# A change to a kernel

A Trainium2 kernel in raw Bass. Each change is traced through the code before it is run; then its result is given, and at the end why.

## The inputs

The reference program's inputs, by name, type and shape:

~~~text
L0_attn_x: float32 [1, 2048, 256]
L0_attn_w_qkv: float32 [256, 768]
L0_attn_w_o: float32 [256, 256]
L0_ffn_ln_w: float32 [256]
L0_ffn_ff_ln_w: float32 [256]
L0_ffn_wq: float32 [256, 2048]
L0_ffn_wk: float32 [256, 512]
L0_ffn_wv: float32 [256, 512]
L0_ffn_wo: float32 [2048, 256]
L0_ffn_gate_w: float32 [256, 8]
L0_ffn_w1: float32 [8, 256, 896]
L0_ffn_w3: float32 [8, 256, 896]
L0_ffn_w2: float32 [8, 896, 256]
~~~

## The kernel

This version passes the check below. Parts that the changes do not touch are left out, as marked.

~~~python
from contextlib import ExitStack
import concourse.bass as bass
import numpy as np
from concourse import mybir
F32 = mybir.dt.float32
F32R = mybir.dt.float32r
BF16 = mybir.dt.bfloat16
ALU = mybir.AluOpType
ACT = mybir.ActivationFunctionType
AX = mybir.AxisListType
P = 128
T = 2048
D = 256
DK = D // P
NT = T // P
CH = 512
NC = T // CH
TPC = CH // P
EPS = 1e-5
NEG = -1e38
HA, HDA = 16, 16
SCALE_A = 1.0 / float(np.sqrt(HDA))
HPT = P // HDA
UA = 2 * D // P
HB, KVB, HDB = 16, 4, 128
SCALE_B = 1.0 / float(np.sqrt(HDB))
REP = HB // KVB
# ... lines 28 to 32 left out
def wait_apart(eng, sem, value, passed):
    eng.wait_ge(sem, value + 1)
    eng.sem_inc(passed, 1)
class Chain:
    def __init__(self, eng, sem, passed, base=0):
        self.eng, self.sem, self.passed, self.base, self.n = eng, sem, passed, base, 0
    def link(self, ins):
        ins.then_inc(self.sem, 1)
        self.n += 1
        wait_apart(self.eng, self.sem, self.base + self.n, self.passed)
class Core:
    def __init__(self, nc, root):
# ... lines 45 to 53 stand in the diff
        self.closed = []
    def keep(self, name, shape, dt=F32):
        return self.root.enter_context(self.nc.sbuf_tensor(name, shape, dt))
    def scratch(self, name, shape, dt=F32):
        return self.nc.dram_tensor(name, shape, dt, kind="Internal").ap()
def phase_sbuf(nc, stack):
    def sb(name, shape, dt=F32):
        return stack.enter_context(nc.sbuf_tensor(name, shape, dt))
    return sb
def raw(ap):
    return ap.bitcast(F32)
def three_products(nc, out, w_hi, w_lo, x_hi, x_lo, first, last):
    nc.tensor.matmul(out, w_hi, x_hi, start=first, stop=False, skip_group_check=True)
    nc.tensor.matmul(out, w_lo, x_hi, start=False, stop=False, skip_group_check=True)
    return nc.tensor.matmul(out, w_hi, x_lo, start=False, stop=last, skip_group_check=True)
def root(core, act, out, var, asked, asked_at, answered):
    act.wait_ge(asked, asked_at + 1)
    core.nc.scalar.activation(out, var, ACT.Sqrt, bias=core.eps[:]).then_inc(answered, 1)
def layer_norm_stats(nc, chain, core, src, answered, answer):
    for t in range(TPC):
        last = nc.vector.bn_stats(core.stats[:, t, :], src(t))
    chain.link(last)
    for t in range(TPC):
        last = nc.vector.bn_aggr(core.mv[:, t, :], core.stats[:, t, :])
# ... lines 78 to 82 left out
        last = nc.vector.bn_stats(core.stats[:, t, :], src(t))
    chain.link(last)
    for t in range(TPC):
        last = nc.vector.bn_aggr(core.mv[:, t, :], core.stats[:, t, :])
# ... lines 87 to 91 left out
def phase_norm(core, tag, mode, hT, gate=None, load=None):
# ... lines 93 to 95 left out
    with ExitStack() as st:
# ... lines 97 to 111 left out
        with nc.Block() as block:
# ... lines 113 to 121 left out
            def _(dve):
# ... lines 123 to 126 left out
                with dve.Fori(0, NC) as c:
                    chain = Chain(dve, chained, core.passed, c * CHAIN)
                    src = core.R if mode == "rms" else core.X
# ... lines 130 to 214 left out
        ps = st.enter_context(nc.psum_tensor("ps_pa", [P, 2, 2, CH], F32))
# ... lines 216 to 219 left out
        stored = [core.sem(f"pa_stored{i}") for i in range(2)]
# ... lines 221 to 294 left out
def phase_attention_a(core, V_all, O_all):
    nc = core.nc
    SR = 4 * HDA
    VW = 32
    NB = 3
# ... lines 300 to 317 left out
        ps = st.enter_context(nc.psum_tensor("ps_aa", [P, 2, 2, CH], F32))
        pm = st.enter_context(nc.psum_tensor("pm_aa", [P, 2, CH], F32))
        po = st.enter_context(nc.psum_tensor("po_aa", [P, CH], F32))
        pt = st.enter_context(nc.psum_tensor("pt_aa", [P, CH], F32))
# ... lines 322 to 327 left out
        scored, exped, valued = core.sem("aa_scored"), core.sem("aa_exped"), core.sem("aa_valued")
        o_copied, o_T, o_summed, o_done = core.sem("aa_o_copied"), core.sem("aa_o_T"), core.sem("aa_o_summed"), core.sem("aa_o_done")
        chained = core.sem("aa_chained")
        def steps(eng, step, peel=0):
# ... lines 332 to 510 left out
                    def finish(i):
                        th = t[0]
                        dve.wait_ge(o_T, th * NC + i + 2)
                        wait(dve, o_done, th * NC + i)
                        src = pt[:, :].rearrange("p (t g v) -> p t v g", t=TPC, v=VW)[:, :, 0:HDA + 1, :]
                        nc.vector.tensor_reduce(osum[:], src, axis=AX.X, op=ALU.add).then_inc(o_summed, 1)
                        dve.wait_ge(o_summed, th * NC + i + 2)
                        nc.vector.reciprocal(orec[:], osum[:, :, HDA:HDA + 1]).then_inc(chained, 1)
                        dve.wait_ge(chained, th * NC + i + 2)
                        nc.vector.tensor_tensor(O_all[:, i * TPC:(i + 1) * TPC, bass.ds(th * HDA, HDA)],
                                                osum[:, :, 0:HDA], orec[:].broadcast_to([P, TPC, HDA]),
                                                ALU.mult).then_inc(o_done, 1)
# ... lines 523 to 543 left out
def phase_output_a(core, O_all, woa_in):
    nc = core.nc
    with ExitStack() as st:
# ... lines 547 to 556 left out
        pt = st.enter_context(nc.psum_tensor("pt_oa", [P, 2, CH], F32))
        py = st.enter_context(nc.psum_tensor("py_oa", [P, 2, CH], F32))
        w_loaded, w_high, w_split = core.sem("oa_w_loaded"), core.sem("oa_w_high"), core.sem("oa_w_split")
        turned, hi_done, lo_done = core.sem("oa_turned"), core.sem("oa_hi"), core.sem("oa_lo")
        y_done, y_out, chained = core.sem("oa_y_done"), core.sem("oa_y_out"), core.sem("oa_chained")
        rooted = core.sem("oa_rooted")
        with nc.Block() as block:
# ... lines 564 to 605 left out
            def _(dve):
# ... lines 607 to 609 left out
                def low(t):
                    dve.wait_ge(hi_done, t + 2)
                    nc.vector.tensor_tensor(ot_lo[:, t % 2, :, :],
                                            pt[:, t % 2, 0:D].rearrange("p (k t) -> p k t", k=DK),
                                            ot_hi[:, t % 2, :, :], ALU.subtract).then_inc(lo_done, 1)
                low(0)
                for t in range(NT):
                    if t + 1 < NT:
                        low(t + 1)
# ... lines 619 to 624 left out
                    ins = nc.vector.tensor_scalar(yn[:], y, mv[:, 0:1], rs[:], ALU.subtract, ALU.mult)
                    ins.then_inc(y_out, 1)
                    dve.wait_ge(y_out, t + 2)
                    chain.link(nc.vector.tensor_tensor(core.X[:, t, :], core.X[:, t, :], yn[:], ALU.add))
def phase_project_b(core, hT, wq_in, wkv_in, cos_in, sin_in):
    nc = core.nc
    hT_hi, hT_lo = hT
# ... lines 632 to 637 stand in the diff
        w_hi = sb("wb_hi", [P, DK, NWC], F32R)
        w_lo = sb("wb_lo", [P, DK, NWC], F32R)
        cos = sb("cos_b", [P, T])
        sin = sb("sin_b", [P, T])
        sw = sb("sw_b", [P, 2, CH])
# ... lines 643 to 645 left out
        v_hi = sb("v_hi_b", [P, 2, KVB * HDB], F32R)
        v_lo = sb("v_lo_b", [P, 2, KVB * HDB], F32R)
        ps = st.enter_context(nc.psum_tensor("ps_pb", [P, 4, CH], F32))
# ... lines 649 to 653 left out
        stored = [core.sem(f"pb_stored{i}") for i in range(2)]
        v_done, v_high, v_low = core.sem("pb_v_done"), core.sem("pb_v_high"), core.sem("pb_v_low")
        v_stored = [core.sem(f"pb_v_stored{i}") for i in range(2)]
        WT = NWC // CH
        pieces = [(dk, w) for dk in range(DK) for w in range(WT)]
        with nc.Block() as block:
            @block.sync
            def _(sp):
# ... lines 662 to 665 left out
                    if n >= 2:
                        sp.wait_ge(w_low, n)
                    sp.dma_start(w_raw[:, n % 2, :, :], wq_in[:, dk, w * 4:(w + 1) * 4, :]).then_inc(loaded[n % 2], 16)
                with sp.Fori(0, NC) as c:
                    for h in range(NH):
# ... lines 671 to 684 stand in the diff
                with pe.Fori(0, NC) as c:
                    for h in range(NH):
                        if h >= 4:
                            pe.wait_ge(cos_done, c * NH + h - 3 + 1)
                            pe.wait_ge(swapped, c * NH + h - 3 + 1)
                        else:
                            pe.wait_ge(cos_done, c * NH + 1)
                            pe.wait_ge(swapped, c * NH + 1)
                        for dk in range(DK):
                            last = three_products(
                                nc, ps[:, h % 4, :], w_hi[:, dk, h * P:(h + 1) * P], w_lo[:, dk, h * P:(h + 1) * P],
                                hT_hi[:, dk, bass.ds(c * CH, CH)], hT_lo[:, dk, bass.ds(c * CH, CH)],
                                dk == 0, dk == DK - 1)
                        last.then_inc(projected, 1)
                pe.wait_ge(cos_done, NC * NH + 1)
                pe.wait_ge(swapped, NC * NH + 1)
# ... lines 701 to 710 left out
            def _(act):
                for n, (dk, w) in enumerate(pieces):
                    act.wait_ge(loaded[n % 2], (n // 2 + 1) * 16 + 1)
                    nc.scalar.activation(w_hi[:, dk, w * CH:(w + 1) * CH],
                                         w_raw[:, n % 2, :, :].rearrange("p a b -> p (a b)"), ACT.Copy).then_inc(w_high, 1)
                with act.Fori(0, NC) as c:
                    for h in range(NH):
                        act.wait_ge(projected, c * NH + h + 2)
                        if h >= 2:
                            act.wait_ge(sin_done, c * NH + h)
                        else:
                            act.wait_ge(sin_done, c * NH + 1)
                        nc.scalar.activation(sw[0:HALF, h % 2, :], ps[HALF:P, h % 4, :], ACT.Copy)
                        nc.scalar.activation(sw[HALF:P, h % 2, :], ps[0:HALF, h % 4, :], ACT.Copy).then_inc(swapped, 1)
# ... lines 725 to 731 stand in the diff
                pool.wait_ge(tab_loaded, 33)
                with pool.Fori(0, NC) as c:
                    for h in range(NH):
                        if h >= 2:
                            pool.wait_ge(r_done, c * NH + h)
                        else:
                            pool.wait_ge(r_done, c * NH + 1)
                        wait_apart(pool, swapped, c * NH + h + 1, core.passed)
                        nc.gpsimd.tensor_tensor(ts[:, h % 2, :], sw[:, h % 2, :], sin[:, bass.ds(c * CH, CH)],
                                                ALU.mult).then_inc(sin_done, 1)
            @block.vector
            def _(dve):
                for n, (dk, w) in enumerate(pieces):
                    dve.wait_ge(w_high, n + 2)
                    nc.vector.tensor_tensor(w_lo[:, dk, w * CH:(w + 1) * CH],
                                            w_raw[:, n % 2, :, :].rearrange("p a b -> p (a b)"),
                                            w_hi[:, dk, w * CH:(w + 1) * CH], ALU.subtract).then_inc(w_low, 1)
                dve.wait_ge(tab_loaded, 33)
                with dve.Fori(0, NC) as c:
                    def cosine(h):
                        dve.wait_ge(swapped, c * NH + h + 2)
                        nc.vector.tensor_tensor(tc[:, h % 2, :], ps[:, h % 4, :], cos[:, bass.ds(c * CH, CH)],
                                                ALU.mult).then_inc(cos_done, 1)
                    dve.wait_ge(r_done, c * NH + 1)
                    cosine(0)
                    for h in range(NH):
                        if h + 1 < NH:
                            dve.wait_ge(r_done, c * NH + h + 1)
# ... lines 760 to 775 stand in the diff
    nc = core.nc
    LEAD = 3
    slots = [TPC * (i + 1) + 1 for i in range(NC)]
    slot0 = [sum(slots[:i]) for i in range(NC)]
    SLOTS = sum(slots)
    tiles0 = [TPC * sum(j + 1 for j in range(i)) for i in range(NC)]
    TILES = TPC * sum(j + 1 for j in range(NC))
    parts = [1, 1, 2, 2]
    part0 = [TPC * sum(parts[:i]) for i in range(NC)]
    PARTS = TPC * sum(parts)
    with ExitStack() as st:
        sb = phase_sbuf(nc, st)
        k_raw = sb("k_raw", [P, T])
        k_hi = sb("k_hi", [P, T], F32R)
        k_lo = sb("k_lo", [P, T], F32R)
        v_hi = sb("v_hi", [P, NT, HDB], F32R)
        v_lo = sb("v_lo", [P, NT, HDB], F32R)
        q_raw = sb("q_raw", [P, 2, CH])
        q_hi = sb("q_hi", [P, 2, CH], F32R)
        q_lo = sb("q_lo", [P, 2, CH], F32R)
        p = sb("p_b", [P, 2, TPC, T])
        pT_hi = sb("pT_hi", [P, 3, CH], F32R)
        pT_lo = sb("pT_lo", [P, 3, CH], F32R)
        mx = sb("mx_b", [P, 4, 2])
        bias = sb("bias_b", [P, 2, TPC])
        rsum = sb("rsum_b", [P, 2, TPC])
        rrec = sb("rrec_b", [P, TPC])
        diag = sb("diag_b", [P, TPC, P])
        r_sb = sb("r_sb_b", [P, CH])
        o_sb = sb("o_sb_b", [P, 2, CH])
# ... lines 806 to 812 stand in the diff
        turned, high, low, valued = (core.sem(f"ab_{n}") for n in ("turned", "high", "low", "valued"))
        inverted, diagonal, spread, spread_out = (core.sem(f"ab_{n}") for n in ("inverted", "diagonal", "spread", "spread_out"))
# ... lines 815 to 821 stand in the diff
            turned_to = 0
            for r in range(TPC):
# ... lines 824 to 830 stand in the diff
                    if turned_to < tiles:
# ... lines 832 to 903 stand in the diff
                            pe.wait_ge(exped, h * NT + (i + 1) * TPC + 1)
                        if n < 3:
                            pe.wait_ge(spread_out, h * NC + 1)
                        elif kt < 3:
                            pe.wait_ge(spread_out, h * NC + i + 1)
                        g = max(0, kt - i * TPC)
                        for r in range(g, TPC):
                            last = nc.tensor.transpose(pt[:, n % 3, r * P:(r + 1) * P],
                                                       p[:, i % 2, r, kt * P:(kt + 1) * P], core.ident[:])
# ... lines 913 to 927 stand in the diff
                        pe.wait_ge(diagonal, h * NC + i + 2)
# ... lines 929 to 981 stand in the diff
                        act.wait_ge(o_ready, h * NC + i + 1)
                        nc.scalar.activation(r_sb[:], pt[:, (slot0[i] + TPC * (i + 1)) % 3, :],
                                             ACT.Copy).then_inc(spread_out, 1)
                    def store(i):
# ... lines 986 to 1067 stand in the diff
        sb = phase_sbuf(nc, st)
        wo = sb("wob", [P, HB, D])
        wo_hi = sb("wob_hi", [P, HB, D], F32R)
        wo_lo = sb("wob_lo", [P, HB, D], F32R)
        o_raw = [sb(f"o_raw{i}", [P, HB, P]) for i in range(2)]
        o_hi = [sb(f"o_hi{i}", [P, HB, P], F32R) for i in range(2)]
        o_lo = [sb(f"o_lo{i}", [P, HB, P], F32R) for i in range(2)]
        py = st.enter_context(nc.psum_tensor("py_ob", [P, 2, CH], F32))
# ... lines 1076 to 1078 left out
        with nc.Block() as block:
            @block.sync
            def _(sp):
                core.open_semaphores(sp)
                sp.dma_start(wo[:], wob_in).then_inc(w_loaded, 16)
                with sp.Fori(0, NT // 2) as j:
                    for i in range(2):
                        sp.wait_ge(lo_done, (2 * j + i - 1 if i == 1 else 2 * j) + 1)
                        sp.dma_start(o_raw[i][:], core.o_b[:, :, bass.ds((2 * j + i) * P, P)]).then_inc(loaded[i], 16)
# ... lines 1088 to 1120 left out
def phase_experts(core, hT, gates, w13_in, w2_in):
# ... lines 1122 to 1124 left out
    with ExitStack() as st:
# ... lines 1126 to 1137 left out
        py = st.enter_context(nc.psum_tensor("py_e", [P, 4, CH], F32))
        loaded, high, low = core.sem("e_loaded"), core.sem("e_w_high"), core.sem("e_w_low")
# ... lines 1140 to 1218 left out
def phase_route(core, gates, tri_in):
    nc = core.nc
    with ExitStack() as st:
# ... lines 1222 to 1229 left out
        loaded, chained, shifted, exped = (core.sem(f"rt_{n}") for n in ("loaded", "chained", "shifted", "exped"))
# ... lines 1231 to 1263 left out
def phase_final(core, out):
    nc = core.nc
    with ExitStack() as st:
        sb = phase_sbuf(nc, st)
        yn = sb("yn_f", [P, TPC, D])
        rooted, stored, chained = core.sem("f_rooted"), core.sem("f_stored"), core.sem("f_chained")
        with nc.Block() as block:
# ... lines 1271 to 1275 left out
            def _(dve):
                for c in range(NC):
                    chain = Chain(dve, chained, core.passed, 5 * c)
                    layer_norm_stats(nc, chain, core, lambda t: core.R[:, c * TPC + t, :], rooted, c + 1)
                    for t in range(TPC):
                        last = nc.vector.tensor_scalar(yn[:, t, :], core.R[:, c * TPC + t, :], core.mv[:, t, 0:1],
                                                       core.rstd[:, t, :], ALU.subtract, ALU.mult)
                    chain.link(last)
                    Xc = core.X[:, c * TPC:(c + 1) * TPC, :]
                    ins = nc.vector.tensor_tensor(Xc, Xc, yn[:], ALU.add)
                    chain.link(ins)
            @block.sync
            def _(sp):
                core.open_semaphores(sp)
                for c in range(NC):
                    sp.wait_ge(chained, 5 * (c + 1) + 1)
                    sp.dma_start(out[:, c * TPC:(c + 1) * TPC, :], core.X[:, c * TPC:(c + 1) * TPC, :]).then_inc(stored, 16)
                sp.wait_ge(stored, NC * 16 + 1)
def program(nc, x, ident, identb, maskq, maskt, wcol, cos_a, sin_a, cos_b, sin_b, wa, woa, wqkv, wob,
            gate, tri, w13, w2, out, stop=99, dbg=None):
# ... lines 1296 to 1304 stand in the diff
        core.ident = core.keep("ident", [P, P])
        core.identb = core.keep("identb", [P, P], BF16)
        core.ones = core.keep("ones", [P, P])
        core.eps = core.keep("eps", [P, 1])
        core.maskq = core.keep("maskq", [P, P], BF16)
        core.maskt = core.keep("maskt", [P, 3 * P + CH], BF16)
        core.wcol = core.keep("wcol", [P, 3, DK])
        core.stats = core.keep("stats", [P, TPC, 6])
        core.mv = core.keep("mv", [P, TPC, 2])
        core.rstd = core.keep("rstd", [P, TPC, 1])
        core.logits = core.keep("logits", [P, NT, NE])
        gates = core.keep("gates", [P, NT, NE])
        gate_w = core.keep("gate_w", [P, DK, NE])
        def load(sp, loaded):
            for dst, src in ((core.X, x), (core.ident, ident), (core.identb, identb), (core.maskq, maskq),
                             (core.maskt, maskt), (core.wcol, wcol), (gate_w, gate)):
                sp.dma_start(dst[:], src).then_inc(loaded, 16)
# ... lines 1322 to 1347 left out
def shape_constants():
    f = np.float32
    pos = np.arange(T, dtype=f)
    half = HDA // 2
# ... lines 1352 to 1361 left out
    maskq = np.where(i[None, :] > i[:, None], NEG, 0.0).astype(bf)
# ... lines 1363 to 1366 left out
    return dict(ident=np.eye(P, dtype=f), identb=np.eye(P, dtype=f).astype(bf), maskq=maskq, maskt=maskt,
                cos_a=cos_a, sin_a=sin_a, cos_b=cos_b, sin_b=sin_b, tri=np.ascontiguousarray(tri))
def layouts(i):
    def rows(w):
# ... lines 1371 to 1405 left out
~~~

## The check

Each version is built for the chip and then run in the instruction-level simulator with its race detector on. The run must end, and the outputs must be finite and agree with the reference within bounds. A version can fail by a data race, a semaphore race, a deadlock, NaN or inf, wrong values, a read of memory that it has not written, or a refusal by the build. The simulator fills memory that was never written with NaN and refuses most reads of bytes that still belong to an earlier tile. The race detector takes semaphore waits and drains, with what follows from them, as order. Queue order serves between TensorE's matmuls and transposes, except in the row-tile case below; on another engine it does not order a compute instruction's write after an earlier compute instruction's read, whatever the distance. It also counts as data races, when nothing orders them, two engines on one PSUM bank and 32-partition quadrant, reads included; two matmuls from different row tiles of one tiling mode into one bank and quadrant; and two Pool instructions in which different Q7 cores both read or both write the same 16 partitions, the cores being counted from each operand's start partition. A wait on an engine's compute instruction covers its earlier compute instructions. Most reads of SBUF or PSUM bytes last written under another tensor's name are refused, padding included.

## Change 1, to the kernel above

~~~diff
--- before.py
+++ after.py
@@ -45,9 +45,11 @@
         self.nc, self.root = nc, root
         self.closed = []
         self.passed = self.sem("passed")
-    def sem(self, name):
-        self.closed.append(self.root.enter_context(self.nc.semaphore(name)))
-        return self.closed[-1]
+    def sem(self, name, plain=False):
+        s = self.root.enter_context(self.nc.semaphore(name))
+        if not plain:
+            self.closed.append(s)
+        return s
     def open_semaphores(self, eng):
         for s in self.closed:
             eng.sem_inc(s, 1)
@@ -632,6 +634,9 @@
     NH = HB + KVB
     HALF = P // 2
     NWC = (HB + 2 * KVB) * HDB
+    def stores_before(h):
+        return sum(2 if k in (HB - 1, NH - 1) else 1 for k in range(h % 2, h, 2))
+    STORES = [stores_before(NH), stores_before(NH + 1)]
     with ExitStack() as st:
         sb = phase_sbuf(nc, st)
         w_raw = sb("wb_raw", [P, 2, 4, P])
@@ -671,14 +676,19 @@
                         sp.wait_ge(r_done, c * NH + h + 2)
                         dst = core.q_b[h] if h < HB else core.k_b[h - HB]
                         sp.dma_start(dst[:, bass.ds(c * CH, CH)], r[:, h % 2, :]).then_inc(stored[h % 2], 16)
+                        if h in (HB - 1, NH - 1):
+                            dst = core.q_b[HB] if h < HB else core.k_b[KVB]
+                            sp.dma_start(dst[:, bass.ds(c * CH, CH)], r[:, h % 2, :]).then_inc(stored[h % 2], 16)
                 for t in range(NT):
                     for part, buf, done in ((0, v_hi, v_high), (1, v_lo, v_low)):
                         sp.wait_ge(done, t + 2)
-                        sp.dma_start(core.v_b[:, part, :, t, :].rearrange("g p d -> p g d"),
+                        sp.dma_start(core.v_b[0:KVB, part, :, t, :].rearrange("g p d -> p g d"),
                                      raw(buf[:, t % 2, :]).rearrange("p (g d) -> p g d", g=KVB)).then_inc(v_stored[t % 2], 16)
+                        sp.dma_start(core.v_b[KVB, part, :, t, :],
+                                     raw(buf[:, t % 2, (KVB - 1) * HDB:])).then_inc(v_stored[t % 2], 16)
                 for i in range(2):
-                    sp.wait_ge(stored[i], NH // 2 * NC * 16 + 1)
-                    sp.wait_ge(v_stored[i], NT // 2 * 32 + 1)
+                    sp.wait_ge(stored[i], STORES[i] * NC * 16 + 1)
+                    sp.wait_ge(v_stored[i], NT // 2 * 64 + 1)
             @block.tensor
             def _(pe):
                 pe.wait_ge(w_low, len(pieces) + 1)
@@ -725,7 +735,7 @@
                 for t in range(NT):
                     act.wait_ge(v_done, t + 2)
                     if t >= 2:
-                        act.wait_ge(v_stored[t % 2], (t // 2) * 32 + 1)
+                        act.wait_ge(v_stored[t % 2], (t // 2) * 64 + 1)
                     nc.scalar.activation(v_hi[:, t % 2, :], ps[:, t % 2, :], ACT.Copy).then_inc(v_high, 1)
             @block.gpsimd
             def _(pool):
@@ -760,16 +770,13 @@
                             cosine(h + 1)
                         dve.wait_ge(sin_done, c * NH + h + 2)
                         dve.wait_ge(cos_done, c * NH + h + 2)
-                        if h >= 2:
-                            dve.wait_ge(stored[h % 2], c * (NH // 2 * 16) + (h // 2) * 16 + 1)
-                        else:
-                            dve.wait_ge(stored[h % 2], c * (NH // 2 * 16) + 1)
+                        dve.wait_ge(stored[h % 2], c * (STORES[h % 2] * 16) + stores_before(h) * 16 + 1)
                         nc.vector.tensor_tensor(r[:, h % 2, :], tc[:, h % 2, :], ts[:, h % 2, :],
                                                 ALU.add).then_inc(r_done, 1)
                 for t in range(NT):
                     dve.wait_ge(v_high, t + 2)
                     if t >= 2:
-                        dve.wait_ge(v_stored[t % 2], (t // 2) * 32 + 1)
+                        dve.wait_ge(v_stored[t % 2], (t // 2) * 64 + 1)
                     nc.vector.tensor_tensor(v_lo[:, t % 2, :], ps[:, t % 2, :], v_hi[:, t % 2, :],
                                             ALU.subtract).then_inc(v_low, 1)
 def phase_attention_b(core):
@@ -806,7 +813,8 @@
         ps = st.enter_context(nc.psum_tensor("ps_ab", [P, T], F32))
         pt = st.enter_context(nc.psum_tensor("pt_ab", [P, 3, CH], F32))
         po = st.enter_context(nc.psum_tensor("po_ab", [P, CH], F32))
-        k_loaded, v_loaded = core.sem("ab_k_loaded"), core.sem("ab_v_loaded")
+        k_loaded = core.sem("ab_k_loaded")
+        v_loaded = [core.sem(f"ab_v_loaded{i}", plain=True) for i in range(2)]
         q_loaded = [core.sem(f"ab_q_loaded{i}") for i in range(2)]
         k_high, k_low, q_high, q_low = (core.sem(f"ab_{n}") for n in ("k_high", "k_low", "q_high", "q_low"))
         scored, maxed, biased, exped = (core.sem(f"ab_{n}") for n in ("scored", "maxed", "biased", "exped"))
@@ -815,7 +823,6 @@
         o_ready = core.sem("ab_o_ready")
         o_stored = [core.sem(f"ab_o_stored{i}") for i in range(2)]
         def beside(i):
-            rows = range(TPC) if i < NC else ()
             tiles = TPC * i
             early = 1 if i == 1 else 0
             order = [("row", 0)] * early
@@ -824,7 +831,9 @@
                 while turned_to < min(tiles, r * i + LEAD):
                     order.append(("turn", turned_to))
                     turned_to += 1
-                if r in rows and r >= early:
+                if i == NC:
+                    order.append(("keys", r))
+                if r >= early:
                     order.append(("row", r))
                 for k in range(r * i, (r + 1) * i):
                     order.append(("product", k))
@@ -832,72 +841,94 @@
                         order.append(("turn", turned_to))
                         turned_to += 1
             return order
-        def heads(eng, group, head):
+        def heads(eng, head):
             with eng.Fori(0, KVB) as g:
-                group(g)
-                with eng.Fori(0, REP) as hh:
-                    head(g, g * REP + hh)
+                with eng.Fori(0, REP - 1) as hh:
+                    head(g, g * REP + hh, False)
+                head(g, g * REP + REP - 1, True)
         with nc.Block() as block:
             @block.sync
             def _(sp):
                 core.open_semaphores(sp)
-                def group(g):
-                    sp.wait_ge(k_low, g + 1)
-                    sp.dma_start(k_raw[:], core.k_b[bass.ds(g, 1), :, :].rearrange("a p t -> (a p) t")).then_inc(k_loaded, 16)
-                    sp.wait_ge(valued, g * (REP * TILES) + 1)
-                    for part, buf in ((0, v_hi), (1, v_lo)):
-                        sp.dma_start(raw(buf[:]), core.v_b[bass.ds(g, 1), part, :, :, :].rearrange("a p t d -> (a p) t d")).then_inc(v_loaded, 16)
-                def head(g, h):
-                    for i in range(NC):
-                        if i >= 2:
-                            sp.wait_ge(q_low, h * NC + i)
-                        else:
-                            sp.wait_ge(q_low, h * NC + 1)
-                        src = core.q_b[bass.ds(h, 1), :, i * CH:(i + 1) * CH].rearrange("a p t -> (a p) t")
-                        sp.dma_start(q_raw[:, i % 2, :], src).then_inc(q_loaded[i % 2], 16)
-                heads(sp, group, head)
+                def load_keys(g):
+                    src = core.k_b[bass.ds(g, 1), :, :].rearrange("a p t -> (a p) t")
+                    sp.dma_start(k_raw[:], src).then_inc(k_loaded, 16)
+                def load_queries(h, i):
+                    src = core.q_b[bass.ds(h, 1), :, i * CH:(i + 1) * CH].rearrange("a p t -> (a p) t")
+                    sp.dma_start(q_raw[:, i % 2, :], src).then_inc(q_loaded[i % 2], 16)
+                def head(g, h, last):
+                    for i in range(1, NC):
+                        sp.wait_ge(q_low, h * NC + i)
+                        load_queries(h, i)
+                    if last:
+                        sp.wait_ge(k_low, (g + 1) * NC + 1)
+                        load_keys(g + 1)
+                    sp.wait_ge(q_low, h * NC + NC)
+                    load_queries(h + 1, 0)
+                load_keys(0)
+                load_queries(0, 0)
+                heads(sp, head)
+                sp.wait_ge(q_low, HB * NC + 1)
+                load_queries(HB, 1)
+                sp.wait_ge(k_loaded, (KVB + 1) * 16 + 1)
                 for i in range(2):
+                    sp.wait_ge(q_loaded[i], (HB * NC // 2 + 1) * 16 + 1)
                     sp.wait_ge(o_stored[i], HB * NC // 2 * 16 + 1)
             @block.gpsimd
             def _(pool):
-                def head(g, h):
+                def load_values(g, half):
+                    t0 = half * NT // 2
+                    for part, buf in ((0, v_hi), (1, v_lo)):
+                        src = core.v_b[bass.ds(g, 1), part, :, t0:t0 + NT // 2, :].rearrange("a p t d -> (a p) t d")
+                        pool.dma_start(raw(buf[:, t0:t0 + NT // 2, :]), src).then_inc(v_loaded[half], 16)
+                def head(g, h, last):
                     for i in range(NC):
+                        if last and i == NC - 1:
+                            pool.wait_ge(valued, h * TILES + tiles0[i] + NT // 2 + 1)
+                            load_values(g + 1, 0)
                         pool.wait_ge(spread, h * NC + i + 1)
                         wait_apart(pool, inverted, h * NC + i + 1, core.passed)
                         for r in range(TPC):
-                            last = nc.gpsimd.tensor_scalar(diag[:, r, :], core.ident[:], rrec[:, r:r + 1], None, ALU.mult)
-                        last.then_inc(diagonal, 1)
-                heads(pool, lambda g: None, head)
+                            ins = nc.gpsimd.tensor_scalar(diag[:, r, :], core.ident[:], rrec[:, r:r + 1], None, ALU.mult)
+                        ins.then_inc(diagonal, 1)
+                    if last:
+                        pool.wait_ge(valued, (h + 1) * TILES + 1)
+                        load_values(g + 1, 1)
+                load_values(0, 0)
+                load_values(0, 1)
+                heads(pool, head)
+                for half in range(2):
+                    pool.wait_ge(v_loaded[half], (KVB + 1) * 32)
             @block.tensor
             def _(pe):
-                def group(g):
-                    wait_apart(pe, k_low, g + 1, core.passed)
-                def head(g, h):
-                    def row(i, r):
-                        if r == 0:
-                            pe.wait_ge(q_low, h * NC + i + 2)
-                        before = h * NT + i * TPC
-                        if i == 0:
+                def row(g, h, i, r):
+                    if r == 0:
+                        pe.wait_ge(q_low, h * NC + i + 2)
+                        pe.wait_ge(k_low, g * NC + i + 2)
+                    before = h * NT + i * TPC
+                    if i == 0:
+                        if not isinstance(h, int):
                             pe.wait_ge(exped, before + 1)
-                        elif i == 1:
-                            pe.wait_ge(exped, (before - TPC + 2 * r + 2 if r < 2 else before + r - 1) + 1)
-                        else:
-                            pe.wait_ge(exped, before + r + 1)
-                        b0 = r * CH if i == 0 else (r % 2) * 2 * CH if i == 1 else 0
-                        for c in range(i + 1):
-                            w = CH if c < i else (r + 1) * P
-                            wide = max(w, 2 * P)
-                            out = ps[:, b0 + c * CH:b0 + c * CH + wide]
-                            last = three_products(nc, out, q_hi[:, i % 2, r * P:(r + 1) * P],
-                                                  q_lo[:, i % 2, r * P:(r + 1) * P],
-                                                  k_hi[:, c * CH:c * CH + wide], k_lo[:, c * CH:c * CH + wide],
-                                                  True, c < i)
-                            if c == i:
-                                e = b0 + c * CH + w
-                                last = nc.tensor.matmul(ps[:, e - P:e], core.identb[:], core.maskq[:],
-                                                        start=False, stop=True, skip_group_check=True)
-                            if c == i or (i >= 2 and c == 1):
-                                last.then_inc(scored, 1)
+                    elif i == 1:
+                        pe.wait_ge(exped, (before - TPC + 2 * r + 2 if r < 2 else before + r - 1) + 1)
+                    else:
+                        pe.wait_ge(exped, before + r + 1)
+                    b0 = r * CH if i == 0 else (r % 2) * 2 * CH if i == 1 else 0
+                    for c in range(i + 1):
+                        w = CH if c < i else (r + 1) * P
+                        wide = max(w, 2 * P)
+                        out = ps[:, b0 + c * CH:b0 + c * CH + wide]
+                        last = three_products(nc, out, q_hi[:, i % 2, r * P:(r + 1) * P],
+                                              q_lo[:, i % 2, r * P:(r + 1) * P],
+                                              k_hi[:, c * CH:c * CH + wide], k_lo[:, c * CH:c * CH + wide],
+                                              True, c < i)
+                        if c == i:
+                            e = b0 + c * CH + w
+                            last = nc.tensor.matmul(ps[:, e - P:e], core.identb[:], core.maskq[:],
+                                                    start=False, stop=True, skip_group_check=True)
+                        if c == i or (i >= 2 and c == 1):
+                            last.then_inc(scored, 1)
+                def head(g, h, last):
                     def turn(i, kt):
                         n = slot0[i] + kt
                         if kt == 0:
@@ -913,15 +944,15 @@
                         last.then_inc(turned, 1)
                     def product(i, kt):
                         n = tiles0[i] + kt
-                        g = max(0, kt - i * TPC)
+                        m = max(0, kt - i * TPC)
                         pe.wait_ge(low, h * TILES + n + 2)
                         pe.wait_ge(high, h * TILES + n + 2)
-                        if i == 0 and kt == 0:
-                            pe.wait_ge(v_loaded, (g0 + 1) * 32 + 1)
+                        if kt == NT // 2 * (i // 2) and i in (0, 2):
+                            pe.wait_ge(v_loaded[i // 2], (g + 1) * 32)
                         if kt == 0:
                             pe.wait_ge(o_ready, h * NC + i + 1)
-                        last = three_products(nc, po[:, g * P:], v_hi[:, kt, :], v_lo[:, kt, :],
-                                              pT_hi[:, n % 3, g * P:], pT_lo[:, n % 3, g * P:],
+                        last = three_products(nc, po[:, m * P:], v_hi[:, kt, :], v_lo[:, kt, :],
+                                              pT_hi[:, n % 3, m * P:], pT_lo[:, n % 3, m * P:],
                                               kt == 0, kt == TPC * (i + 1) - 1)
                         last.then_inc(valued, 1)
                     def finish(i):
@@ -929,53 +960,53 @@
                         n = slot0[i] + TPC * (i + 1)
                         nc.tensor.matmul(pt[:, n % 3, :], core.ones[:], diag[:].rearrange("p r q -> p (r q)"),
                                          start=True, stop=True, skip_group_check=True).then_inc(spread, 1)
-                    g0 = g
-                    for i in range(NC + 1):
+                    for i in range(1, NC + 1):
                         for what, n in beside(i):
-                            if what == "row":
-                                row(i, n)
+                            if what == "row" and i < NC:
+                                row(g, h, i, n)
+                            elif what == "row":
+                                row(g + last, h + 1, 0, n)
                             elif what == "turn":
                                 turn(i - 1, n)
-                            else:
+                            elif what == "product":
                                 product(i - 1, n)
-                        if i >= 1:
-                            finish(i - 1)
-                heads(pe, group, head)
+                        finish(i - 1)
+                for r in range(TPC):
+                    row(0, 0, 0, r)
+                heads(pe, head)
             @block.scalar
             def _(act):
-                def group(g):
+                def k_split(g, c):
                     act.wait_ge(k_loaded, (g + 1) * 16 + 1)
-                    act.wait_ge(scored, g * (REP * PARTS) + 1)
-                    nc.scalar.activation(k_hi[:], k_raw[:], ACT.Copy).then_inc(k_high, 1)
-                def head(g, h):
-                    def q_split(i):
-                        act.wait_ge(q_loaded[i % 2], h * (NC // 2 * 16) + (i // 2 + 1) * 16 + 1)
-                        if i >= 2:
-                            act.wait_ge(scored, h * PARTS + part0[i - 1] + 1)
-                        else:
-                            act.wait_ge(scored, h * PARTS + 1)
-                        nc.scalar.activation(q_hi[:, i % 2, :], q_raw[:, i % 2, :], ACT.Copy).then_inc(q_high, 1)
-                    def exp_row(i, r):
-                        act.wait_ge(biased, h * NT + i * TPC + r + 2)
-                        if i >= 2:
-                            act.wait_ge(turned, h * TILES + tiles0[i - 1] + 1)
-                        else:
-                            act.wait_ge(turned, h * TILES + 1)
-                        if i >= 2:
-                            act.wait_ge(inverted, h * NC + i)
-                        else:
-                            act.wait_ge(inverted, h * NC + 1)
-                        b0 = r * CH if i == 0 else (r % 2) * 2 * CH if i == 1 else 0
-                        w = (i * TPC + r + 1) * P
-                        nc.scalar.activation(p[:, i % 2, r, 0:w], ps[:, b0:b0 + w], ACT.Exp,
-                                             bias=bias[:, i % 2, r:r + 1], scale=SCALE_B,
-                                             accum_out=rsum[:, i % 2, r:r + 1]).then_inc(exped, 1)
+                    nc.scalar.activation(k_hi[:, c * CH:(c + 1) * CH], k_raw[:, c * CH:(c + 1) * CH],
+                                         ACT.Copy).then_inc(k_high, 1)
+                def q_split(h, i):
+                    act.wait_ge(q_loaded[i % 2], h * (NC // 2 * 16) + (i // 2 + 1) * 16 + 1)
+                    if i >= 1:
+                        act.wait_ge(scored, h * PARTS + part0[i - 1] + 1)
+                    elif not isinstance(h, int):
+                        act.wait_ge(scored, h * PARTS - TPC * parts[NC - 1] + 1)
+                    nc.scalar.activation(q_hi[:, i % 2, :], q_raw[:, i % 2, :], ACT.Copy).then_inc(q_high, 1)
+                def exp_row(h, i, r):
+                    act.wait_ge(biased, h * NT + i * TPC + r + 2)
+                    if i >= 1:
+                        act.wait_ge(turned, h * TILES + tiles0[i - 1] + 1)
+                        act.wait_ge(inverted, h * NC + i)
+                    elif not isinstance(h, int):
+                        act.wait_ge(turned, h * TILES - TPC * NC + 1)
+                        act.wait_ge(inverted, h * NC)
+                    b0 = r * CH if i == 0 else (r % 2) * 2 * CH if i == 1 else 0
+                    w = (i * TPC + r + 1) * P
+                    nc.scalar.activation(p[:, i % 2, r, 0:w], ps[:, b0:b0 + w], ACT.Exp,
+                                         bias=bias[:, i % 2, r:r + 1], scale=SCALE_B,
+                                         accum_out=rsum[:, i % 2, r:r + 1]).then_inc(exped, 1)
+                def head(g, h, last):
                     def high_part(i, kt):
                         n = tiles0[i] + kt
-                        g = max(0, kt - i * TPC)
+                        m = max(0, kt - i * TPC)
                         act.wait_ge(turned, h * TILES + n + 2)
                         act.wait_ge(valued, h * TILES + max(0, n - 2) + 1)
-                        nc.scalar.activation(pT_hi[:, n % 3, g * P:], pt[:, (slot0[i] + kt) % 3, g * P:],
+                        nc.scalar.activation(pT_hi[:, n % 3, m * P:], pt[:, (slot0[i] + kt) % 3, m * P:],
                                              ACT.Copy).then_inc(high, 1)
                     def spread_copy(i):
                         act.wait_ge(spread, h * NC + i + 2)
@@ -986,82 +1017,103 @@
                         act.wait_ge(o_ready, h * NC + i + 2)
                         dst = core.o_b[:, bass.ds(h, 1), i * CH:(i + 1) * CH].rearrange("p a t -> p (a t)")
                         act.dma_start(dst, o_sb[:, i % 2, :]).then_inc(o_stored[i % 2], 16)
-                    q_split(0)
-                    for i in range(NC + 1):
+                    for i in range(1, NC + 1):
+                        if i == NC:
+                            q_split(h + 1, 0)
                         for what, n in beside(i):
                             if what == "row":
-                                exp_row(i, n)
-                                if n == 0 and i + 1 < NC:
-                                    q_split(i + 1)
-                                if n == 1 and i >= 2:
-                                    store(i - 2)
+                                if i < NC:
+                                    exp_row(h, i, n)
+                                else:
+                                    exp_row(h + 1, 0, n)
+                                if n == 1:
+                                    if i == NC:
+                                        q_split(h + 1, 1)
+                                    elif i + 1 < NC:
+                                        q_split(h, i + 1)
+                                    if i >= 2:
+                                        store(i - 2)
                             elif what == "turn":
                                 high_part(i - 1, n)
-                                if i == NC and n == LEAD:
-                                    store(NC - 2)
-                        if i >= 1:
-                            spread_copy(i - 1)
+                            elif what == "keys" and last:
+                                if n == 0:
+                                    act.wait_ge(scored, (h + 1) * PARTS + 1)
+                                k_split(g + 1, n)
+                        spread_copy(i - 1)
                     store(NC - 1)
-                heads(act, group, head)
+                for c in range(NC):
+                    k_split(0, c)
+                q_split(0, 0)
+                for r in range(TPC):
+                    exp_row(0, 0, r)
+                q_split(0, 1)
+                heads(act, head)
             @block.vector
             def _(dve):
-                def group(g):
-                    dve.wait_ge(k_high, g + 2)
-                    nc.vector.tensor_tensor(k_lo[:], k_raw[:], k_hi[:], ALU.subtract).then_inc(k_low, 1)
-                def head(g, h):
-                    def q_split(i):
-                        dve.wait_ge(q_high, h * NC + i + 2)
-                        nc.vector.tensor_tensor(q_lo[:, i % 2, :], q_raw[:, i % 2, :], q_hi[:, i % 2, :],
-                                                ALU.subtract).then_inc(q_low, 1)
-                    def max_row(i, r):
-                        b0 = r * CH if i == 0 else (r % 2) * 2 * CH if i == 1 else 0
-                        w = (i * TPC + r + 1) * P
-                        s0 = h * PARTS + part0[i] + r * parts[i]
-                        cuts = [0, w] if parts[i] == 1 else [0, 2 * CH, w]
-                        for k in range(parts[i]):
-                            dve.wait_ge(scored, s0 + k + 2)
-                            last = nc.vector.tensor_reduce(mx[:, r, k:k + 1], ps[:, b0 + cuts[k]:b0 + cuts[k + 1]],
-                                                           axis=AX.X, op=ALU.max, negate=True)
-                            last.then_inc(maxed, 1)
-                        dve.wait_ge(maxed, s0 + parts[i] + 1)
-                        other = mx[:, r, 1:2] if parts[i] == 2 else mx[:, r, 0:1]
-                        if i < 2:
-                            dve.wait_ge(exped, h * NT + i * TPC + 1)
-                        nc.vector.tensor_scalar(bias[:, i % 2, r:r + 1], mx[:, r, 0:1], other, SCALE_B,
-                                                ALU.min, ALU.mult).then_inc(biased, 1)
+                def k_split(g, c):
+                    dve.wait_ge(k_high, g * NC + c + 2)
+                    nc.vector.tensor_tensor(k_lo[:, c * CH:(c + 1) * CH], k_raw[:, c * CH:(c + 1) * CH],
+                                            k_hi[:, c * CH:(c + 1) * CH], ALU.subtract).then_inc(k_low, 1)
+                def q_split(h, i):
+                    dve.wait_ge(q_high, h * NC + i + 2)
+                    nc.vector.tensor_tensor(q_lo[:, i % 2, :], q_raw[:, i % 2, :], q_hi[:, i % 2, :],
+                                            ALU.subtract).then_inc(q_low, 1)
+                def max_row(h, i, r):
+                    b0 = r * CH if i == 0 else (r % 2) * 2 * CH if i == 1 else 0
+                    w = (i * TPC + r + 1) * P
+                    s0 = h * PARTS + part0[i] + r * parts[i]
+                    cuts = [0, w] if parts[i] == 1 else [0, 2 * CH, w]
+                    for k in range(parts[i]):
+                        dve.wait_ge(scored, s0 + k + 2)
+                        nc.vector.tensor_reduce(mx[:, r, k:k + 1], ps[:, b0 + cuts[k]:b0 + cuts[k + 1]],
+                                                axis=AX.X, op=ALU.max, negate=True).then_inc(maxed, 1)
+                    dve.wait_ge(maxed, s0 + parts[i] + 1)
+                    other = mx[:, r, 1:2] if parts[i] == 2 else mx[:, r, 0:1]
+                    nc.vector.tensor_scalar(bias[:, i % 2, r:r + 1], mx[:, r, 0:1], other, SCALE_B,
+                                            ALU.min, ALU.mult).then_inc(biased, 1)
+                def head(g, h, last):
                     def low_part(i, kt):
                         n = tiles0[i] + kt
-                        g = max(0, kt - i * TPC)
+                        m = max(0, kt - i * TPC)
                         dve.wait_ge(high, h * TILES + n + 2)
-                        nc.vector.tensor_tensor(pT_lo[:, n % 3, g * P:], pt[:, (slot0[i] + kt) % 3, g * P:],
-                                                pT_hi[:, n % 3, g * P:], ALU.subtract).then_inc(low, 1)
+                        nc.vector.tensor_tensor(pT_lo[:, n % 3, m * P:], pt[:, (slot0[i] + kt) % 3, m * P:],
+                                                pT_hi[:, n % 3, m * P:], ALU.subtract).then_inc(low, 1)
                     def invert(i):
                         dve.wait_ge(exped, h * NT + (i + 1) * TPC + 1)
                         dve.wait_ge(diagonal, h * NC + i + 1)
                         nc.vector.reciprocal(rrec[:], rsum[:, i % 2, :]).then_inc(inverted, 1)
                     def output(i):
                         dve.wait_ge(spread_out, h * NC + i + 2)
-                        if i >= 2:
-                            dve.wait_ge(o_stored[i % 2], h * (NC // 2 * 16) + (i // 2) * 16 + 1)
-                        else:
-                            dve.wait_ge(o_stored[i % 2], h * (NC // 2 * 16) + 1)
+                        dve.wait_ge(o_stored[i % 2], h * (NC // 2 * 16) + (i // 2) * 16 + 1)
                         nc.vector.tensor_tensor(o_sb[:, i % 2, :], po[:], r_sb[:], ALU.mult).then_inc(o_ready, 1)
-                    q_split(0)
-                    for i in range(NC + 1):
+                    for i in range(1, NC + 1):
                         if i == NC:
-                            invert(NC - 1)
+                            q_split(h + 1, 0)
                         for what, n in beside(i):
                             if what == "row":
-                                max_row(i, n)
-                                if n == 0 and i + 1 < NC:
-                                    q_split(i + 1)
-                                if n == 0 and i >= 1:
+                                if i < NC:
+                                    max_row(h, i, n)
+                                else:
+                                    max_row(h + 1, 0, n)
+                                if n == 0:
                                     invert(i - 1)
+                                if n == 1:
+                                    if i == NC:
+                                        q_split(h + 1, 1)
+                                    elif i + 1 < NC:
+                                        q_split(h, i + 1)
                             elif what == "turn":
                                 low_part(i - 1, n)
-                        if i >= 1:
-                            output(i - 1)
-                heads(dve, group, head)
+                            elif what == "keys" and last:
+                                k_split(g + 1, n)
+                        output(i - 1)
+                for c in range(NC):
+                    k_split(0, c)
+                q_split(0, 0)
+                for r in range(TPC):
+                    max_row(0, 0, r)
+                q_split(0, 1)
+                heads(dve, head)
 def phase_output_b(core, wob_in):
     nc = core.nc
     with ExitStack() as st:
@@ -1296,9 +1348,9 @@
     with ExitStack() as root:
         core = Core(nc, root)
         core.qk_a = core.scratch("qk_a", [2 * HA, 2, HDA, T])
-        core.q_b = core.scratch("q_b", [HB, P, T])
-        core.k_b = core.scratch("k_b", [KVB, P, T])
-        core.v_b = core.scratch("v_b", [KVB, 2, P, NT, HDB])
+        core.q_b = core.scratch("q_b", [HB + 1, P, T])
+        core.k_b = core.scratch("k_b", [KVB + 1, P, T])
+        core.v_b = core.scratch("v_b", [KVB + 1, 2, P, NT, HDB])
         core.o_b = core.scratch("o_b", [P, HB, T])
         core.X = core.keep("X", [P, NT, D])
         core.R = core.keep("R", [P, NT, D])
~~~

### Trace

**Step 1. The hunks in order.**
- `sem(..., plain=False)`: a plain semaphore stays out of `closed`, so it starts at 0, not 1.
- `stores_before`, `STORES`: counts for `stored[0..1]` in the projection.
- sp of the projection: second stores of `r` into `q_b[HB]` and `k_b[KVB]`, second stores of the last V group into `v_b[KVB]`; totals changed.
- act and dve of the projection: `v_stored` now counts 64 per t, `stored` counts `STORES`.
- Attention b: `v_loaded` becomes two plain semaphores fed by Pool DMAs.
- `beside`: rows for every i, and "keys" items at i == NC.
- `heads`: REP - 1 heads in the inner loop, the last head of a group separate.
- sp, pool, pe, act, dve: K split into chunks, V loaded in halves, chunk 0 of head h+1 moved beside chunk 3 of head h, one phantom head 16.
- `program`: `q_b`, `k_b`, `v_b` grow by one entry.

**Step 2. Projection counts.** NH = 20. Even h: k = 0,2..18 contains neither 15 nor 19, so `STORES[0]` = 10. Odd h: ten values, 15 and 19 doubled, so 12. At h = 17, `stores_before` = 1,3..15 = 9, which covers both stores of h = 15 before `r[:, 1]` is rewritten. At h = 0 or 1 the count is 0, and `c * (STORES[h % 2] * 16)` covers the previous c. Can a later increment help this wait? A store of h needs `r_done` of h, which follows the wait, so no.

**Step 3. V stores.** Each t gives two parts with two DMAs, 64. Act waits `(t // 2) * 64 + 1`, all stores of same-parity predecessors. The hi store of t needs `v_high` of t, after that wait, so it cannot fill the count early. The final `NT // 2 * 64` is 8 per parity. The slice `buf[:, t % 2, 384:512]` is [128,128], as is its destination.

**Step 4. `beside` by hand.** i = 1: row0, turns 0 to 2, product0, turn3, row1, product1, row2, product2, row3, product3. i = 4: turns 0 to 2, keys0, row0, product0, turn3 and so on, with keys n always before row n. PE has no branch for "keys" and skips it. Constants: `tiles0` = 0,4,12,24, TILES 40; `part0` = 0,4,8,16, PARTS 24; `slot0` = 0,5,14,27.

**Step 5. Query buffers.** `load_queries(h, i)` waits `q_low >= h*4+i`; less the opening 1, that is h*4+i-1 splits, through (h, i-2), the last reader of `q_raw[i%2]`. For (h+1, 0) the wait h*4+4 means (h, 2) is split. Act's `q_split(h+1, 0)` waits for (h+1)*24-8 scores, through chunk 2, the last use of `q_hi[0]`. `q_split(h+1, 1)` waits (h+1)*24, through chunk 3. DVE's `q_lo` write follows `q_high`. The phantom (16,1) load is issued after the loops once `q_low` shows 64 splits, the last of which comes at i = 2 of head 15. Each `q_loaded` gets 33 loads, matching the final wait.

**Step 6. Keys.** Could act overwrite `k_hi` while PE reads the old group? At n = 0 act waits `scored >= (h+1)*24+1`, every row of the group's last head. DVE writes `k_lo` only after `k_high`, so it inherits that. The new head's row of chunk 0 waits `k_low >= (g+1)*4+2`, chunk 0 split; while chunks 1 to 3 are being written, PE reads columns 0 to 511 only. Row i waits for chunk i. `k_raw` is reloaded after `k_low >= (g+1)*4+1`, all four chunks read by both engines. `k_b[4]` is written at h = 19, so the phantom reads real data.

**Step 7. Value halves.** Half 0 is reloaded after `valued >= h*40+24+8+1`: tiles kt 0 to 7 of chunk 3 are done, and no later product of that head reads half 0. Half 1 follows (h+1)*40 products. PE waits at i = 0, kt = 0 for half 0 and at i = 2, kt = 8 for half 1; chunk 1 stops at kt = 7. The value `(g+1)*32` is the full count of both DMAs from base 0, and the next pair starts only after products behind that wait. This respects the Trainium skill's DMA page, where only the full sum over the DMAs sharing a semaphore shows that all has landed. F32R viewed as F32 is no cast.

**Step 8. Pool's first loads.** `load_values(0, 0)` waits on nothing, while `v_b` was stored by sp's DMAs in the preceding block. Sp waits for those stores at that block's end, so order depends on the block boundary joining the engines. The boundary's code is not printed; no fault follows from the printed lines, though it remains the least visible spot.

**Step 9. The removed `exped` wait in `max_row`.** `bias[:, i%2, r]` was read by exp two chunks earlier. For (h+1, 0) DVE waits `scored`, and PE's row waits `exped >= (h+1)*16+1`, all of head h. For chunk 1, row 0 waits h*16+2 exps, also past head h-1. The bias write is therefore ordered. The same chain covers the same-engine rewrite of `mx`: (1,0) and (1,1) follow exps that follow the `biased` reads of those rows.

**Step 10. PSUM and `p`.** Chunk 0 row r uses bank r of `ps` after all of chunk 3 is exped. Chunk 1 row 0 uses banks 0 and 1 after two exps, row 1 banks 2 and 3 after four. `exp_row(h+1, 0)` writes `p[0]` and `rsum[0]` while chunk 3 uses index 1; its waits are (h+1)*40-16 turns, through chunk 2, and the invert of chunk 2. Slot 43 of `pt` lies in bank 1, and turns with n < 3 wait `spread_out >= h*4+1`.

**Step 11. Is there a cycle at i = 4?** PE: turns 0 to 2, row0, product0. Act: `q_split`, high 0 to 2, keys0, exp row0, high 3. DVE: `q_split`, low 0 to 2, keys0, max row0, `invert(3)`. High 0 to 2 need at most 24 products, already done. Row0 needs the key split, which needs scores from i = 3 and loads that sp issues earlier. High 3 needs product0, which follows row0 and needs only low and high 0. Pool waits for eight products of chunk 3 before its diagonal; those need no diagonal of chunk 3. `store(2)` needs `output(2)`, finished at i = 3. No cycle.

**Step 12. Tail and names.** In `product`, `g` was renamed m, so `v_loaded` sees the head's g; `turn` keeps a local g. Phantom work of act, DVE and PE precedes the last store, output and spread on each engine, and sp waits for the stores. Pool drains 160 per half.

**Step 13. Weighing.** No fault was found. The riskiest access is the half-0 V reload beside running products, closed by `pool.wait_ge(valued, h * TILES + tiles0[i] + NT // 2 + 1)`; the residual doubt is the block boundary before Pool's first loads. The forecast is a pass.

Verdict before the run: it passes the check (chance of passing: 83 in 100).

### Result

The version passed the check.

## Why change 1 passed

A near version deadlocked:

~~~text
DeadlockException: Deadlock detected!
simulate(): machine quiescent with 6 timeline(s) still parked — deadlock:
  The program has branches, so an instruction said to be still to come may never run.
  Core 0: ACT is stuck at I-8400 (EventSemaphore, just before kernel.py:987): ab_q_loaded1 (Sem189) is 513 and must be >= 529. Everything found on this core that adds to it has run; SP I-6084 (DMACopy, kernel.py:858) is the last in program order.
[cut]
~~~

From that version to this one:

~~~diff
--- before.py
+++ after.py
@@ -869,7 +869,9 @@
                 load_queries(0, 0)
                 heads(sp, head)
+                sp.wait_ge(q_low, HB * NC + 1)
+                load_queries(HB, 1)
                 sp.wait_ge(k_loaded, (KVB + 1) * 16 + 1)
                 for i in range(2):
-                    sp.wait_ge(q_loaded[i], (HB * NC // 2 + (i == 0)) * 16 + 1)
+                    sp.wait_ge(q_loaded[i], (HB * NC // 2 + 1) * 16 + 1)
                     sp.wait_ge(o_stored[i], HB * NC // 2 * 16 + 1)
             @block.gpsimd
~~~

The riskiest place is the phantom head 16. At `i == NC` of head 15, act runs `q_split(h + 1, 1)`, whose wait is `act.wait_ge(q_loaded[i % 2], h * (NC // 2 * 16) + (i // 2 + 1) * 16 + 1)` with h = 16 and i = 1: 16 * 32 + 16 + 1 = 529.

Inside sp's `head`, `q_loaded[1]` gets two loads per head, 32 in all. With the opening increment, 1 + 32 * 16 = 513. Chunk 0 of head 16 is prefetched by `load_queries(h + 1, 0)`; chunk 1 is not.

The added `load_queries(HB, 1)` supplies the 33rd load. Its guard, `q_low >= HB * NC + 1`, is met by 64 splits. The last of these, (15, 3), comes at i = 2 of head 15, so the guard does not depend on the phantom work.

The near version lacks these two lines. Its message reports `ab_q_loaded1` at 513, needing 529, with every increment found already run. The other parked timelines are cut; likely they wait behind ACT.

The deciding rule comes from code and message together: a wait must not exceed the opening value plus all increments issued. The final waits agree: both parities now expect 33 * 16 + 1 = 529, where the near version's `(i == 0)` asked 513 of parity 1.

The trace in hindsight. The forecast was right. Step 5 decided it: it gave each `q_loaded` 33 loads and showed that the phantom (16,1) load is released by 64 splits, the last at i = 2 of head 15. Step 11's check for a cycle leaves that load out, but step 5 covers it. One phrase of step 11 is false: product0 of chunk 3 does not need "only low and high 0", because at `kt == 0` it also waits `o_ready`; `output(2)` meets that wait at i = 3, so there is still no cycle. Step 8 rested on the unprinted block boundary; the pass settles in the simulator that Pool's first loads are ordered after the stores into `v_b`. The pass settles nothing about the chip.

To carry over. When work for the next loop trip is moved into the current one, list every wait that the extra last trip makes on each engine. Check that the loads issued, peeled ones included, raise the semaphore to each waited value.
